# A change to a kernel

A Trainium2 kernel in raw Bass. Each change is traced through the code before it is run; then its result is given, and at the end why.

## The inputs

The reference program's inputs, by name, type and shape:

~~~text
L0_attn_x: float32 [16, 256, 256]
L0_attn_Wk: float32 [256, 256]
L0_attn_Wv: float32 [256, 256]
L0_attn_Wr: float32 [256, 256]
L0_attn_Wo: float32 [256, 256]
L0_attn_tm_k: float32 [1, 1, 256]
L0_attn_tm_v: float32 [1, 1, 256]
L0_attn_tm_r: float32 [1, 1, 256]
L0_attn_time_decay: float32 [256]
L0_attn_time_first: float32 [256]
L0_attn_ln_g: float32 [256]
L0_attn_ln_b: float32 [256]
L0_ffn_weight: float32 [256, 256]
L0_ffn_bias: float32 [256]
L1_attn_Wqa: float32 [256, 192]
L1_attn_q_ln_w: float32 [192]
L1_attn_Wqb: float32 [192, 3072]
L1_attn_Wkva: float32 [256, 128]
L1_attn_kv_ln_w: float32 [64]
L1_attn_Wkvb: float32 [64, 4096]
L1_attn_Wo: float32 [2048, 256]
L1_ffn_wq_gate: int32 [704, 256]
L1_ffn_s_gate: float32 [704]
L1_ffn_wq_up: int32 [704, 256]
L1_ffn_s_up: float32 [704]
L1_ffn_wq_down: int32 [256, 704]
L1_ffn_s_down: float32 [256]
L2_attn_W: float32 [256, 256]
L2_attn_g1: float32 [16]
L2_attn_g2: float32 [16]
L2_attn_g3: float32 [16]
L2_ffn_weight: float32 [256, 256]
L2_ffn_scale: float32 [256]
L2_ffn_expert_masks: float32 [32, 256, 256]
L2_ffn_router_w: float32 [32, 256]
L3_attn_w_qkv: float32 [768, 256]
L3_attn_b_qkv: float32 [768]
L3_attn_w_dense: float32 [256, 256]
L3_attn_b_dense: float32 [256]
L3_ffn_gate_w: float32 [16, 256]
L3_ffn_w_gate: float32 [16, 256, 176]
L3_ffn_w_up: float32 [16, 256, 176]
L3_ffn_w_down: float32 [16, 176, 256]
L3_ffn_sw_gate: float32 [256, 352]
L3_ffn_sw_up: float32 [256, 352]
L3_ffn_sw_down: float32 [352, 256]
~~~

## The kernel

This version passes the check below. Parts that the changes do not touch are left out, as marked.

~~~python
import numpy as np
import concourse.bass as bass
from concourse import mybir
from contextlib import ExitStack, contextmanager
F32 = mybir.dt.float32
BF16 = mybir.dt.bfloat16
I32 = mybir.dt.int32
U32 = mybir.dt.uint32
ALU = mybir.AluOpType
ACT = mybir.ActivationFunctionType
AX = mybir.AxisListType
P = 128
D = 256
DH = D // P
B, T = 16, 256
N = B * T
NT = N // P
# ... lines 18 to 21 left out
        self.eng, self.sem, self.per, self.base, self.n = eng, sem, per, 0, 0
    def start(self, t, at=0):
        self.base, self.n = t * self.per + at, 0
# ... lines 25 to 42 left out
class Core:
    def __init__(self, nc, dram, stack):
        self.nc, self.dram = nc, dram
        self.X = stack.enter_context(nc.sbuf_tensor("X", [P, NT, D], F32))
        self.ident = stack.enter_context(nc.sbuf_tensor("ident", [P, P], F32))
        self.identb = stack.enter_context(nc.sbuf_tensor("identb", [P, P], BF16))
        self.half = stack.enter_context(nc.sbuf_tensor("minus_half", [P, 64], F32))
        self.stats = stack.enter_context(nc.sbuf_tensor("bn_stats", [P, NT, 6], F32))
        self.mean = stack.enter_context(nc.sbuf_tensor("mean", [P, NT], F32))
        self.rstd = stack.enter_context(nc.sbuf_tensor("rstd", [P, NT], F32))
# ... lines 53 to 59 left out
        self.PS = stack.enter_context(nc.psum_tensor("banks", [P, 8, 512], F32))
    @contextmanager
    def stage(self, name):
        nc, sems = self.nc, []
        with ExitStack() as stack:
            def sb(tag, shape, dt=F32):
                return stack.enter_context(nc.sbuf_tensor(f"{name}_{tag}", shape, dt))
# ... lines 67 to 93 left out
        stats_done, own, var_ready, rstd_done = sem("stats"), sem("own"), sem("var"), sem("rstd")
# ... lines 95 to 118 left out
    nc, X, PS = core.nc, core.X, core.PS
# ... lines 120 to 127 left out
    nc, X, PS = core.nc, core.X, core.PS
    START = -1e38
    with core.stage("rw") as (sb, sem):
        W = sb("W", [P, 3, DH, D])
# ... lines 132 to 135 left out
        first = sb("first", [P, DH])
        negdecay = sb("negdecay", [P, DH, T])
        xn = sb("xn", [P, 2, TPB, D])
# ... lines 139 to 141 left out
        ex = sb("ex", [P, 2, 4, DH, T])
# ... lines 143 to 148 left out
        loaded, zeroed, edges, clamped = sem("loaded"), sem("zeroed"), sem("edges"), sem("clamped")
        exp_ready, weights_ready, xn_ready, xn_free = sem("expd"), sem("weights"), sem("xn_ready"), sem("xn_free")
        xt_ps, xt_ready, kvr_ready, r_free, kv_free = sem("xt_ps"), sem("xt_ready"), sem("kvr"), sem("r_free"), sem("kv_free")
        pp_ready, q_ready, args_dve, args_pool = sem("pp_ready"), sem("q_ready"), sem("args_d"), sem("args_p")
        exps_ready, scans_ready, e2v_ready, nd_ready = sem("exps"), sem("scans"), sem("e2v_ready"), sem("nd_ready")
# ... lines 154 to 337 left out
    nc, X, PS = core.nc, core.X, core.PS
# ... lines 339 to 346 left out
        loaded, w_ready, n_ready, ng_ready, rn_ready = (sem(x) for x in ("loaded", "w_ready", "n_ready", "ng_ready", "rn_ready"))
        rt_ps, rt_ready, y_ps, added, own = (sem(x) for x in ("rt_ps", "rt_ready", "y_ps", "added", "own"))
# ... lines 349 to 368 left out
                def add(t, u):
                    dve.wait_ge(y_ps, t + 1)
                    dve.tensor_tensor(out=X[:, bass.ds(t, 1), :], in0=X[:, bass.ds(t, 1), :], in1=PS[:, 2 + u, 0:D],
                                      op=ALU.add).then_inc(added, 1)
# ... lines 373 to 404 left out
                def front(t, u):
                    pe.wait_ge(rn_ready, t + 1)
                    for h in range(DH):
                        last = pe.transpose(PS[:, u, h * P:h * P + P], rn[:, u, h * P:h * P + P], core.ident[:, :])
                    last.then_inc(rt_ps, 1)
# ... lines 410 to 416 left out
def ahead(eng, n, first, body):
    first(0, 0)
    with eng.Fori(0, n // 2 - 1) as i:
        body(2 * i, 0, True)
        body(2 * i + 1, 1, True)
    body(n - 2, 0, True)
    body(n - 1, 1, False)
# ... lines 424 to 432 left out
    nc, X, PS = core.nc, core.X, core.PS
# ... lines 434 to 436 left out
        W = sb("W", [P, DH, D])
# ... lines 438 to 440 left out
        bias = sb("bias", [P, D])
        xn = sb("xn", [P, 2, D])
        xT = sb("xT", [P, 2, DH, P])
        loaded, ones_ready, part_ready, total_ps, w_ready = (sem(x) for x in ("loaded", "ones", "part", "total", "w_ready"))
        own, xn_ready, biased, xt_ps, xt_ready, y_ps, added = (
            sem(x) for x in ("own", "xn_ready", "biased", "xt_ps", "xt_ready", "y_ps", "added"))
# ... lines 447 to 484 left out
                def add(t, u):
                    dve.wait_ge(y_ps, t + 1)
                    dve.wait_ge(biased, t + 1)
                    dve.tensor_tensor(out=X[:, bass.ds(t, 1), :], in0=X[:, bass.ds(t, 1), :], in1=PS[:, 2 + u, 0:D],
                                      op=ALU.add).then_inc(added, 1)
# ... lines 490 to 510 left out
                def front(t, u):
                    pe.wait_ge(xn_ready, t + 1)
                    for h in range(DH):
                        last = pe.transpose(PS[:, u, h * P:h * P + P], xn[:, u, h * P:h * P + P], core.ident[:, :])
                    last.then_inc(xt_ps, 1)
# ... lines 516 to 524 left out
GT = 4
def blocks(hid):
    return [min(P, hid - at) for at in range(0, hid, P)]
def gated_ffn(core, tag, hid, prepare, router=None):
    nc, X, PS = core.nc, core.X, core.PS
# ... lines 530 to 536 left out
        xn = sb("xn", [P, 2, GT, D])
        xT = sb("xT", [P, 2, DH, GT * P])
# ... lines 539 to 542 left out
        xn_ready, xt_ps, xt_ready, gu_ps, silu_ready, h_ready, y_ps, added, lg_ps, lg_ready, n_stored, n_free = (
            sem(x) for x in ("xn_ready", "xt_ps", "xt_ready", "gu_ps", "silu", "h_ready", "y_ps", "added", "lg_ps",
                             "lg_ready", "n_stored", "n_free"))
# ... lines 546 to 656 left out
        load_g, load_u, load_d, own, gate_made = (sem(x) for x in ("load_g", "load_u", "load_d", "own", "gate_made"))
# ... lines 658 to 684 left out
HEADS = 16
NOPE, ROPE, VDIM = 128, 64, 128
QL, KL = 192, 64
# ... lines 688 to 690 left out
def latent_attention(core):
    with ExitStack() as keep:
        def sb(tag, shape, dt=F32):
            return keep.enter_context(core.nc.sbuf_tensor("la_" + tag, shape, dt))
# ... lines 695 to 701 left out
    nc, PS = core.nc, core.PS
# ... lines 703 to 711 left out
        loaded, loaded_o, own, prod_ps, prod_free, prod2_ps, rope_done = (
            sem(x) for x in ("loaded", "loaded_o", "own", "prod_ps", "prod_free", "prod2", "rope"))
# ... lines 714 to 761 left out
def latent_heads(core, q1, q2, out):
    nc, X, PS = core.nc, core.X, core.PS
# ... lines 764 to 769 left out
    with core.stage("lh") as (sb, sem):
# ... lines 771 to 774 left out
        mask = sb("mask", [P, P], BF16)
        xn = sb("xn", [P, TPB, D])
        xT = sb("xT", [P, DH, T])
# ... lines 778 to 787 left out
        KT = sb("KT", [P, 2, T])
# ... lines 789 to 791 left out
        QT = sb("QT", [P, 2, HEADS, T])
        negm = sb("negm", [P, 4])
# ... lines 794 to 797 left out
        rz = sb("rz", [P, 4])
# ... lines 799 to 803 left out
        S = {n: sem(n) for n in names}
        with nc.Block() as block:
# ... lines 806 to 815 left out
                def tokens(b):
                    pe.wait_ge(S["xn_ready"], b + 1)
                    for h in range(DH):
                        for k in range(TPB):
                            last = pe.transpose(PS[:, 5, h * T + k * P:h * T + k * P + P], xn[:, k, h * P:h * P + P],
                                                core.ident[:, :])
                    last.then_inc(S["xt_ps"], 1)
# ... lines 823 to 881 left out
                def output(b, g):
                    for k in range(TPB):
                        last = pe.matmul(PS[:, 7, k * D:k * D + D], oT[:, g % 2, k * P:k * P + P], out[:, g, :],
                                         start=(g == 0 and k == 0), stop=(g == PAIRS - 1 and k == TPB - 1),
                                         skip_group_check=True)
                    if g == PAIRS - 1:
                        last.then_inc(S["y_ps"], 1)
# ... lines 889 to 950 left out
                def finish(b, u):
                    pe.wait_ge(S["ot_ready"], PAIRS * b + PAIRS - 1)
                    turn_latents(b, PAIRS - 1)
                    output(b, PAIRS - 2)
                    pe.wait_ge(S["ot_ready"], PAIRS * b + PAIRS)
                    output(b, PAIRS - 1)
                overlapped(pe, B, first, body, finish)
            @block.scalar
            def _(act):
                link = Chain(act, S["own2"], 2 * TPB)
                def tokens(b):
                    act.wait_ge(S["xt_ps"], b + 1)
                    act.activation(xT[:, :, :], PS[:, 5, :].rearrange("p (h t) -> p h t", h=DH),
                                   ACT.Copy).then_inc(S["xt_ready"], 1)
# ... lines 965 to 979 left out
                def turned(b, u):
                    act.wait_ge(S["qct_ps"], b + 1)
                    act.activation(qc1[:, :], PS[:, 6, 0:T], ACT.Copy)
                    act.activation(qc2[:, :], PS[0:R2, 6, T:2 * T], ACT.Copy).then_inc(S["qct_ready"], 1)
                    act.wait_ge(S["kt_ps"], b + 1)
                    act.activation(KT[:, u, :], PS[:, 5, 0:T], ACT.Copy).then_inc(S["kt_ready"], 1)
# ... lines 986 to 990 left out
                def turn(b, u, i):
                    if i % 2 == 0:
                        k, j = i // 4, i % 4
                        act.wait_ge(S["qt_ps"], 8 * b + i + 1)
                        act.activation(QT[:, u, 4 * j:4 * j + 4, k * P:k * P + P],
                                       PS[:, 5, :].rearrange("p (h t) -> p h t", h=4), ACT.Copy).then_inc(S["qt_a"], 1)
                def exps(b, g):
# ... lines 998 to 1004 left out
                def first(b, u):
# ... lines 1006 to 1014 left out
                def body(b, u, prev, more):
# ... lines 1016 to 1075 left out
            def _(dve):
# ... lines 1077 to 1093 left out
                def turn(b, u, i):
                    if i % 2:
                        k, j = i // 4, i % 4
                        dve.wait_ge(S["qt_ps"], 8 * b + i + 1)
                        dve.tensor_copy(QT[:, u, 4 * j:4 * j + 4, k * P:k * P + P],
                                        PS[:, 6, :].rearrange("p (h t) -> p h t", h=4)).then_inc(S["qt_d"], 1)
                def maxima(b, g):
                    dve.wait_ge(S["s_ps"], PAIRS * b + g + 1)
                    dve.tensor_reduce(out=negm[:, 0:2], in_=PS[:, 0, :].rearrange("p (i t) -> p i t", i=2),
                                      axis=AX.X, op=ALU.max, negate=True)
                    link.start(b, g)
                    link(dve.tensor_reduce(out=negm[:, 2:4], in_=PS[:, 1, 0:T].rearrange("p (i t) -> p i t", i=2),
                                           axis=AX.X, op=ALU.max, negate=True))
                    dve.sem_inc(S["negm_ready"], 1)
                def finish_latents(b, g):
                    dve.wait_ge(S["o_ps"], PAIRS * b + g + 1)
                    o = PS[:, 4, 0:4 * W1].rearrange("p (q i c) -> p q i c", q=2, i=2)
                    dve.reciprocal(out=rz[:, :], in_=o[:, :, :, KL]).then_inc(S["rz_ready"], 1)
# ... lines 1112 to 1118 left out
                def add(b):
                    dve.wait_ge(S["y_ps"], b + 1)
                    t = TPB * b
                    dve.tensor_tensor(out=X[:, bass.ds(t, TPB), :], in0=X[:, bass.ds(t, TPB), :],
                                      in1=PS[:, 7, :].rearrange("p (k d) -> p k d", k=TPB), op=ALU.add).then_inc(S["added"], 1)
                def first(b, u):
                    normalise(b)
                    latents(b, u)
                    for i in range(8):
                        turn(b, u, i)
                    maxima(b, 0)
                def body(b, u, prev, more):
                    for g in range(PAIRS):
                        if g == 0 and more:
                            normalise(b + 1)
                        dve.wait_ge(S["pt_ps"], PAIRS * b + g + 1)
                        dve.tensor_copy(t1[:, g % 2, :, :],
                                        PS[:, 3, 0:T].rearrange("p (i t) -> p i t", i=2)).then_inc(S["pt_d"], 1)
                        if g + 1 < PAIRS:
                            maxima(b, g + 1)
                        elif more:
                            maxima(b + 1, 0)
                        if g == 1 and more:
                            latents(b + 1, 1 - u)
                        if more:
                            for i in TURNS.get(g, ((), ()))[0]:
                                turn(b + 1, 1 - u, i)
                        finish_latents(b, g)
                        if g >= 1:
                            turned_latents(b, g - 1)
                        elif prev:
                            turned_latents(b - 1, PAIRS - 1)
                        if g == 1 and prev:
                            add(b - 1)
                        if more:
                            for i in TURNS.get(g, ((), ()))[1]:
                                turn(b + 1, 1 - u, i)
                def finish(b, u):
                    turned_latents(b, PAIRS - 1)
# ... lines 1158 to 1164 stand in the diff
    at = h * P + P - HD - HD * (h % HPH)
    return padded[:, at:at + P]
def head_masks(pool, link, hmask):
    link(pool.memset(hmask[:, :], 1.0))
    link(pool.affine_select(out=hmask[:, :], in_=hmask[:, :], compare_op=ALU.is_ge, fill=0.0, base=0,
                            pattern=[[-HD, HPH]], channel_multiplier=1))
    link(pool.affine_select(out=hmask[:, :], in_=hmask[:, :], compare_op=ALU.is_ge, fill=0.0, base=HD - 1,
                            pattern=[[HD, HPH]], channel_multiplier=-1))
def mask_keys(pool, KTm, KT, hmask, half, n):
    return pool.tensor_tensor(out=KTm[:, half * HPH:half * HPH + HPH, :],
                              in0=KT[:, half:half + 1, :].broadcast_to([P, HPH, n]),
                              in1=hmask[:, :].rearrange("p (h t) -> p h t", t=1).broadcast_to([P, HPH, n]), op=ALU.mult)
def double_attention(core):
    nc, X, PS = core.nc, core.X, core.PS
    PAIRS = HEADS // 2
    statistics(core, "4", X, LN_EPS)
    with core.stage("da") as (sb, sem):
        WT = sb("WT", [P, DH, D])
        W = sb("W", [P, DH, D])
        g = sb("g", [P, 3, HEADS, HD])
        zero = sb("zero", [P, 2048])
        hmask = sb("hmask", [P, HPH])
        xn = sb("xn", [P, TPB, D])
        xT = sb("xT", [P, DH, T])
        w = sb("w", [P, TPB * HEADS, HD])
        sq = sb("sq", [P, TPB * HEADS, HD])
# ... lines 1191 to 1194 left out
        QT = sb("QT", [P, 2, DH, T])
        KT = sb("KT", [P, DH, T])
        KTm = sb("KTm", [P, 2, HEADS, T])
        negm = sb("negm", [P, 2, 2, TPB])
        z = sb("z", [P, 2, 2, TPB])
        rz = sb("rz", [P, 2, 2, TPB])
        ex = sb("ex", [P, 2, 2, TPB, T])
        diag = sb("diag", [P, 2, 2, TPB, P])
        G = sb("G", [P, 2, 2, TPB, T])
        yT = sb("yT", [P, DH, T])
        S = {n: sem(n) for n in (
            "loaded padded zeroed stored hmade xn_ready xt_ps xt_ready w_ps w_ready sq_ready ms_ready rs_ready n_ready "
            "qk_ready v_ready qt_ps qt_ready kt_ps kt_ready km_ready s_ps negm_ready exp_done diag_ready pt_ps g_ready "
            "y_ps y_ready out_ps added own ownr").split()}
        with nc.Block() as block:
            @block.sync
            def _(sp):
                sp.dma_start(WT[:, :, :], core.dram["W2T"].rearrange("(h p) e -> p h e", p=P)).then_inc(S["loaded"], 16)
                sp.dma_start(W[:, :, :], core.dram["W2"].rearrange("(h p) e -> p h e", p=P)).then_inc(S["loaded"], 16)
# ... lines 1214 to 1220 left out
            def _(pe):
                pe.wait_ge(S["loaded"], 3 * 16)
                def tokens(b):
                    pe.wait_ge(S["xn_ready"], b + 1)
                    for h in range(DH):
                        for k in range(TPB):
                            last = pe.transpose(PS[:, 7, h * T + k * P:h * T + k * P + P], xn[:, k, h * P:h * P + P],
                                                core.ident[:, :])
                    last.then_inc(S["xt_ps"], 1)
                def project(b):
# ... lines 1231 to 1236 left out
                def turn(b, a, ready):
                    for h in range(DH):
                        for k in range(TPB):
                            last = pe.transpose(PS[:, 7, h * T + k * P:h * T + k * P + P], q[:, a, k, h * P:h * P + P],
                                                core.ident[:, :])
                    last.then_inc(ready, 1)
                def output(b):
# ... lines 1244 to 1249 left out
                def scores(b, u, c):
# ... lines 1251 to 1258 left out
                def first(b, u):
# ... lines 1260 to 1268 left out
                def body(b, u, prev, more):
# ... lines 1270 to 1315 left out
                def finish(b, u):
                    pe.wait_ge(S["added"], b)
                    output(b)
                overlapped(pe, B, first, body, finish)
            @block.scalar
            def _(act):
                act.sem_inc(S["y_ready"], 1)
# ... lines 1323 to 1325 left out
                def heads_of(half, b):
                    act.wait_ge(S["y_ps"], 2 * b + half + 1)
                    act.activation(yT[:, half, :], PS[:, 6, 0:T], ACT.Copy).then_inc(S["y_ready"], 1)
                def exps(b, c):
# ... lines 1330 to 1332 left out
                    for i in range(2):
                        for k in range(TPB):
                            last = act.activation(ex[:, w_, i, k, :], PS[:, 2 * w_ + i, k * T:k * T + T], ACT.Exp,
                                                  bias=negm[:, w_, i, k:k + 1], accum_out=z[:, w_, i, k:k + 1])
                    last.then_inc(S["exp_done"], 1)
                def first(b, u):
# ... lines 1339 to 1343 left out
                    for i in range(2):
                        for k in range(TPB):
                            last = act.activation(ex[:, 0, i, k, :], PS[:, i, k * T:k * T + T], ACT.Exp,
                                                  bias=negm[:, 0, i, k:k + 1], accum_out=z[:, 0, i, k:k + 1])
# ... lines 1348 to 1367 left out
                def finish(b, u):
                    heads_of(1, b)
# ... lines 1370 to 1424 left out
                def maxima(b, c):
                    w_ = c % 2
                    dve.wait_ge(S["s_ps"], PAIRS * b + c + 1)
                    dve.tensor_reduce(out=negm[:, w_, :, :].rearrange("p i k -> p (i k)"),
                                      in_=PS[:, 2 * w_:2 * w_ + 2, :].rearrange("p i (k t) -> p (i k) t", k=TPB),
                                      axis=AX.X, op=ALU.max, negate=True).then_inc(S["negm_ready"], 1)
# ... lines 1431 to 1449 left out
                def add(b):
                    dve.wait_ge(S["out_ps"], b + 1)
                    t = TPB * b
                    dve.tensor_tensor(out=X[:, bass.ds(t, TPB), :], in0=X[:, bass.ds(t, TPB), :],
                                      in1=PS[:, 7, :].rearrange("p (k d) -> p k d", k=TPB), op=ALU.add).then_inc(S["added"], 1)
                def first(b, u):
                    normalise(b)
                    squares(b)
                    queries(b)
                    maxima(b, 0)
                    maxima(b, 1)
                    diagonals(b, 0)
# ... lines 1462 to 1480 left out
                def finish(b, u):
                    add(b)
# ... lines 1483 to 1487 left out
def masked_experts(core):
    nc = core.nc
    statistics(core, "5", core.X, LN_EPS)
    with ExitStack() as keep:
        def sb(tag, shape, dt=F32):
            return keep.enter_context(nc.sbuf_tensor("me_" + tag, shape, dt))
# ... lines 1494 to 1505 left out
    nc, X, PS = core.nc, core.X, core.PS
    with core.stage("rl") as (sb, sem):
        R = sb("R", [P, DH, EXPERTS])
        xn = sb("xn", [P, 2, D])
        xT = sb("xT", [P, 2, DH, P])
        loaded, xn_ready, kept, xt_ps, xt_ready, lg_ps, lg_free = (
            sem(x) for x in ("loaded", "xn_ready", "kept", "xt_ps", "xt_ready", "lg_ps", "lg_free"))
# ... lines 1513 to 1535 left out
                def front(t, u):
                    act.wait_ge(xt_ps, t + 1)
                    act.activation(xT[:, u, :, :], PS[:, u, 0:D].rearrange("p (h t) -> p h t", h=DH),
                                   ACT.Copy).then_inc(xt_ready, 1)
# ... lines 1540 to 1546 left out
                def front(t, u):
                    pe.wait_ge(xn_ready, t + 1)
                    for h in range(DH):
                        last = pe.transpose(PS[:, u, h * P:h * P + P], xn[:, u, h * P:h * P + P], core.ident[:, :])
                    last.then_inc(xt_ps, 1)
# ... lines 1552 to 1559 left out
    nc, X, PS = core.nc, core.X, core.PS
# ... lines 1561 to 1566 left out
        before = sb("before", [P, P], BF16)
# ... lines 1568 to 1572 left out
        first = sb("first", [P, NT])
# ... lines 1574 to 1582 left out
        S = {n: sem(n) for n in "made x_stored x_loaded shifted exp_done hot_ready count_ps own table_ready table_stored table_loaded".split()}
# ... lines 1584 to 1677 left out
def expert_tiles(core, rows, slot, expert):
    nc, PS = core.nc, core.PS
    ROUND = 1.5 * 2.0 ** 23
    NB = 4
    with core.stage("et") as (sb, sem):
        wq = sb("wq", [P, DH, D])
        scale = sb("scale", [P, D])
        x = sb("x", [P, NB, D])
        mask = sb("mask", [P, NB, DH, D])
        Wm = sb("Wm", [P, 2, DH, D])
        xT = sb("xT", [P, 2, DH, P])
        y = sb("y", [P, NB, D])
        S = {n: sem(n) for n in "w_loaded own w_ready scattered free wm_ready xt_ps xt_ready y_ps y_read wm_free".split()}
# ... lines 1691 to 1697 left out
        with nc.Block() as block:
# ... lines 1699 to 1723 left out
            def _(dve):
# ... lines 1725 to 1734 left out
                def step(i, k):
                    s = NB * i + k
                    dve.wait_ge(S["xt_ps"], s + 1)
                    dve.tensor_copy(xT[:, k % 2, :, :], PS[:, k % 2, 0:D].rearrange("p (h t) -> p h t", h=DH)).then_inc(S["xt_ready"], 1)
                    dve.wait_ge(S["y_ps"], s + 1)
# ... lines 1740 to 1743 left out
            def _(pe):
                def front(i, k):
                    pe.wait_ge(x_in[k], 16 * i + 16)
                    for h in range(DH):
                        last = pe.transpose(PS[:, k % 2, h * P:h * P + P], x[:, k, h * P:h * P + P], core.ident[:, :])
                    last.then_inc(S["xt_ps"], 1)
                def back(i, k):
                    s = NB * i + k
                    pe.wait_ge(S["xt_ready"], s + 1)
# ... lines 1753 to 1757 left out
                    last.then_inc(S["y_ps"], 1)
# ... lines 1759 to 1763 left out
            def _(act):
# ... lines 1765 to 1767 left out
                def step(i, k):
                    s = NB * i + k
                    act.wait_ge(S["y_ps"], s + 1)
                    act.wait_ge(y_out[k], 16 * i + 16)
                    act.activation(y[:, k, :], PS[:, 2 + k % 2, 0:D], ACT.Copy).then_inc(S["y_read"], 1)
# ... lines 1773 to 1777 left out
def collect_top1(core, rows, slot_x, weight_x, Xc):
    nc, X = core.nc, core.X
    with core.stage("ct") as (sb, sem):
        fetched = [sem(f"fetched{k}") for k in range(4)]
        with nc.Block() as block:
            @block.gpsimd
            def _(pool):
                for t in range(NT):
                    pool.indirect_dma_start(out=rows[:, t, :], out_offset=None, in_=core.slots_y[:, :],
                                            in_offset=bass.IndirectOffsetOnAxis(ap=slot_x[:, t:t + 1], axis=0)).then_inc(fetched[t // 8], 16)
            @block.vector
            def _(dve):
                for k in range(4):
                    dve.wait_ge(fetched[k], 8 * 16)
                    with dve.Fori(8 * k, 8 * k + 8) as t:
                        dve.scalar_tensor_tensor(out=X[:, bass.ds(t, 1), :], in0=rows[:, bass.ds(t, 1), :],
                                                 scalar=weight_x[:, bass.ds(t, 1)], in1=Xc[:, bass.ds(t, 1), :],
                                                 op0=ALU.mult, op1=ALU.add)
def crossed_attention(core):
# ... lines 1797 to 1839 stand in the diff
                link(pool.affine_select(out=m, in_=m, compare_op=ALU.is_ge, fill=-1e30, base=0,
                                        pattern=[[0, G4], [-B, TL], [0, B]], channel_multiplier=1))
# ... lines 1842 to 1847 stand in the diff
                in_pairs(pool, NT, step)
            @block.tensor
# ... lines 1850 to 2032 stand in the diff
SHARED = 352
CAP = P
def routed_experts(core):
    nc = core.nc
    statistics(core, "7", core.X, LN_EPS)
    with ExitStack() as keep:
        def sb(tag, shape, dt=F32):
            return keep.enter_context(nc.sbuf_tensor("re_" + tag, shape, dt))
        R = sb("R", [P, DH, E4])
        logits = sb("logits", [P, NT, E4])
        place = sb("place", [P, E4], I32)
        weight = sb("weight", [P, E4])
# ... lines 2045 to 2052 left out
        loaded, zeroed = sem("loaded"), sem("zeroed")
# ... lines 2054 to 2069 left out
def route_top4(core, logits, place, weight):
    nc, X, PS = core.nc, core.X, core.PS
    C = 6
    with core.stage("r4") as (sb, sem):
# ... lines 2074 to 2106 left out
        S = {n: sem(n) for n in "made shifted exp_done masks_ready chosen_ready rank_ps own tell_ready hit_ready hit_used told_ps x_stored".split()}
        with nc.Block() as block:
# ... lines 2109 to 2134 left out
            def _(pe):
# ... lines 2136 to 2149 left out
                pe.matmul(PS[:, 1, 0:E4 * C], zero[:, :], zero[:, 0:E4 * C], start=False, stop=True,
                          skip_group_check=True).then_inc(S["told_ps"], 1)
# ... lines 2152 to 2232 left out
    nc, PS = core.nc, core.PS
# ... lines 2234 to 2236 left out
        xT = sb("xT", [P, 2, DH, P])
# ... lines 2238 to 2243 left out
        S = {n: sem(n) for n in "w_used g_used xt_ps xt_ready gu_ps silu mid_ready mt_ps mt_ready y_ps y_ready y_free own added copied".split()}
# ... lines 2245 to 2336 left out
        core = Core(nc, dram, stack)
# ... lines 2338 to 2347 left out
        loaded = sem("loaded")
# ... lines 2349 to 2400 left out
    half = lambda w: np.concatenate([w[..., 0::2], w[..., 1::2]], -1)
# ... lines 2402 to 2437 left out
    arrays, dram = {}, {}
# ... lines 2439 to 2441 left out
        dram[name] = nc.dram_tensor(f"in_{name}_dram", a.shape, mybir.dt.from_np(a.dtype), kind="ExternalInput").ap()
# ... lines 2443 to 2450 left out
~~~

## The check

Each version is built for the chip and then run in the instruction-level simulator with its race detector on. The run must end, and the outputs must be finite and agree with the reference within bounds. A version can fail by a data race, a semaphore race, a deadlock, NaN or inf, wrong values, a read of memory that it has not written, or a refusal by the build. The simulator fills memory that was never written with NaN and refuses most reads of bytes that still belong to an earlier tile.

## Change 1, to the kernel above

~~~diff
--- before.py
+++ after.py
@@ -1158,7 +1158,6 @@
                     add(b)
                 overlapped(dve, B, first, body, finish)
 HD = 16
-PAD = 32
 HPH = P // HD
 SLOTS = NT + 32
 def head_window(padded, h):
@@ -1797,43 +1796,46 @@
     nc, X, PS = core.nc, core.X, core.PS
     G4 = 4
     NG4 = HEADS // G4
-    V1 = HD + 1
     statistics(core, "6", X, LN_EPS)
     with core.stage("ca") as (sb, sem):
         W = sb("W", [P, DH, 3 * D])
-        bias = sb("bias", [P, 3, HEADS, HD])
+        bias = sb("bias", [P, 3, D])
         Wo = sb("Wo", [P, DH, D])
         bias_o = sb("bias_o", [P, D])
         mask = sb("mask", [P, G4, TL, B], BF16)
-        xn = sb("xn", [P, 2, D])
-        xT = sb("xT", [P, 2, DH, P])
-        q = sb("q", [P, 2, 2, HEADS, PAD])
-        v = sb("v", [P, 2, HEADS, V1])
-        QT = sb("QT", [P, 2, 2, NG4, P])
+        hmask = sb("hmask", [P, HPH])
+        xn = sb("xn", [P, D])
+        xT = sb("xT", [P, DH, P])
+        qk = sb("qk", [P, 2, D])
+        v = sb("v", [P, 2, HEADS * P + P - HD])
+        QT = sb("QT", [P, 2, DH, P])
+        KT = sb("KT", [P, DH, P])
+        KTm = sb("KTm", [P, 2, HEADS, P])
         negm = sb("negm", [P, 2, G4])
+        z = sb("z", [P, 2, G4])
+        rz = sb("rz", [P, 2, G4])
         ex = sb("ex", [P, 2, G4, P])
-        eT = sb("eT", [P, 2, G4, P])
-        rz = sb("rz", [P, 2, HEADS])
-        y = sb("y", [P, 2, D])
+        diag = sb("diag", [P, 2, G4, P])
+        PT = sb("PT", [P, 2, G4, P])
         yT = sb("yT", [P, 2, DH, P])
         S = {n: sem(n) for n in (
-            "loaded padded scaled masked xn_ready biased xt_ps xt_ready qkv_ps qkv_ready qt_ps qt_a qt_d s_ps negm_ready "
-            "exp_done et_ps et_ready o_ps y_ready yt_ps yt_ready out_ps added own own2 ownm").split()}
+            "loaded padded masked hmade ownm xn_ready biased xt_ps xt_ready qkv_ps qkv_ready qt_ps kt_ps qt_ready kt_ready "
+            "km_ready s_ps negm_ready exp_done diag_ready pt_ps pt_ready y_ps y_ready out_ps added own").split()}
         with nc.Block() as block:
             @block.sync
             def _(sp):
                 sp.dma_start(W[:, :, :], core.dram["w_qkvT"].rearrange("(h p) e -> p h e", p=P)).then_inc(S["loaded"], 16)
-                sp.dma_start(bias[:, :, :, :], core.dram["b_qkv"].rearrange("p (a h d) -> p a h d", a=3, h=HEADS)).then_inc(S["loaded"], 16)
+                sp.dma_start(bias[:, :, :], core.dram["b_qkv"].rearrange("p (a d) -> p a d", a=3)).then_inc(S["loaded"], 16)
                 sp.dma_start(Wo[:, :, :], core.dram["w_denseT"].rearrange("(h p) e -> p h e", p=P)).then_inc(S["loaded"], 16)
                 sp.dma_start(bias_o[:, :], core.dram["b_dense"]).then_inc(S["loaded"], 16)
             @block.gpsimd
             def _(pool):
-                pool.memset(q[:, :, :, :, :], 0.0).then_inc(S["padded"], 1)
-                pool.memset(v[:, :, :, HD:V1], 1.0).then_inc(S["padded"], 1)
+                pool.memset(v[:, :, :], 0.0).then_inc(S["padded"], 1)
+                head_masks(pool, Chain(pool, S["hmade"], 3), hmask)
                 link = Chain(pool, S["ownm"], 4)
                 m = mask[:, :, :, :]
                 link(pool.memset(m, 0.0))
-                link(pool.affine_select(out=m, in_=m, compare_op=ALU.is_ge, fill=-1e4 * HD ** 0.5, base=0,
+                link(pool.affine_select(out=m, in_=m, compare_op=ALU.is_ge, fill=-1e4, base=0,
                                         pattern=[[0, G4], [-B, TL], [-1, B]], channel_multiplier=1))
                 link(pool.affine_select(out=m, in_=m, compare_op=ALU.is_ge, fill=-1e30, base=B - 1,
                                         pattern=[[0, G4], [B, TL], [0, B]], channel_multiplier=-1))
@@ -1842,6 +1844,13 @@
                 pool.sem_inc(S["masked"], 1)
                 pool.wait_ge(S["loaded"], 4 * 16)
                 def step(t, u):
+                    pool.wait_ge(S["kt_ready"], t + 1)
+                    for c in range(NG4):
+                        r = slice(G4 * c % HPH, G4 * c % HPH + G4)
+                        pool.tensor_tensor(out=KTm[:, u, G4 * c:G4 * c + G4, :],
+                                           in0=KT[:, c // 2:c // 2 + 1, :].broadcast_to([P, G4, P]),
+                                           in1=hmask[:, r].rearrange("p (h t) -> p h t", t=1).broadcast_to([P, G4, P]),
+                                           op=ALU.mult).then_inc(S["km_ready"], 1)
                     pool.wait_ge(S["xn_ready"], t + 1)
                     pool.tensor_tensor(out=X[:, bass.ds(t, 1), :], in0=X[:, bass.ds(t, 1), :], in1=bias_o[:, :],
                                        op=ALU.add).then_inc(S["biased"], 1)
@@ -1850,183 +1859,184 @@
             def _(pe):
                 pe.wait_ge(S["loaded"], 4 * 16)
                 pe.wait_ge(S["masked"], 1)
-                def tokens(t, u):
+                def tokens(t):
                     pe.wait_ge(S["xn_ready"], t + 1)
                     for h in range(DH):
-                        last = pe.transpose(PS[:, 0, h * P:h * P + P], xn[:, u, h * P:h * P + P], core.ident[:, :])
+                        last = pe.transpose(PS[:, 5, h * P:h * P + P], xn[:, h * P:h * P + P], core.ident[:, :])
                     last.then_inc(S["xt_ps"], 1)
-                def project(t, u):
+                def project(t):
                     pe.wait_ge(S["xt_ready"], t + 1)
-                    for bank, at, n in ((1, 0, 2 * D), (2, 2 * D, D)):
+                    for bank, at, n in ((6, 0, 2 * D), (7, 2 * D, D)):
                         for h in range(DH):
-                            last = pe.matmul(PS[:, bank, 0:n], xT[:, u, h, :], W[:, h, at:at + n], start=(h == 0), stop=(h == DH - 1))
+                            last = pe.matmul(PS[:, bank, 0:n], xT[:, h, :], W[:, h, at:at + n], start=(h == 0), stop=(h == DH - 1))
                     last.then_inc(S["qkv_ps"], 1)
-                def heads(t, u):
+                def heads(t):
                     pe.wait_ge(S["qkv_ready"], t + 1)
-                    for a in range(2):
-                        for c in range(NG4):
-                            last = pe.transpose(PS[:, 1 + a, c * P:c * P + P], q[:, u, a, G4 * c:G4 * c + G4, :], core.ident[:, :])
-                        last.then_inc(S["qt_ps"], 1)
+                    for a, ready in ((1, S["kt_ps"]), (0, S["qt_ps"])):
+                        for h in range(DH):
+                            last = pe.transpose(PS[:, 5, (a * DH + h) * P:(a * DH + h) * P + P], qk[:, a, h * P:h * P + P],
+                                                core.ident[:, :])
+                        last.then_inc(ready, 1)
                 def scores(t, u, c):
-                    w = c % 2
-                    pe.wait_ge(S["exp_done"], NG4 * t + c + 1)
-                    pe.matmul(PS[:, 3 + w, :], core.identb[:, :], mask[:, :, :, :], start=True, stop=False, skip_group_check=True)
-                    r = slice(c * PAD, c * PAD + PAD)
-                    for i in range(G4):
-                        last = pe.matmul(PS[:, 3 + w, i * P:i * P + P], QT[r, u, 0, i, :], QT[r, u, 1, i, :],
-                                         start=False, stop=(i == G4 - 1), skip_group_check=True)
-                    last.then_inc(S["s_ps"], 1)
-                def turn(t, u, c):
-                    w = c % 2
-                    pe.wait_ge(S["exp_done"], NG4 * t + c + 3)
-                    pe.wait_ge(S["et_ready"], NG4 * t + c + 1)
-                    for i in range(G4):
-                        last = pe.transpose(PS[:, 5 + w, i * P:i * P + P], ex[:, w, i, :], core.ident[:, :])
-                    last.then_inc(S["et_ps"], 1)
-                def mix(t, u, c):
-                    w = c % 2
-                    pe.wait_ge(S["et_ready"], NG4 * t + c + 3)
                     if c == 0:
-                        pe.wait_ge(S["added"], t + 1)
-                    for i in range(G4):
-                        h = G4 * i + c
-                        last = pe.matmul(PS[:, 7, h * V1:h * V1 + V1], eT[:, w, i, :], v[:, u, h, :], start=True, stop=True)
-                    if c == NG4 - 1:
-                        last.then_inc(S["o_ps"], 1)
+                        pe.wait_ge(S["qt_ready"], t + 1)
+                    pe.wait_ge(S["km_ready"], NG4 * t + c + 1)
+                    pe.matmul(PS[:, c % 2, :], core.identb[:, :], mask[:, :, :, :], start=True, stop=False)
+                    pe.matmul(PS[:, c % 2, :], QT[:, u, c // 2, :], KTm[:, u, G4 * c:G4 * c + G4, :],
+                              start=False, stop=True).then_inc(S["s_ps"], 1)
                 def output(t, u):
-                    pe.wait_ge(S["y_ready"], t + 2)
-                    for h in range(DH):
-                        last = pe.transpose(PS[:, 7, h * P:h * P + P], y[:, u, h * P:h * P + P], core.ident[:, :])
-                    last.then_inc(S["yt_ps"], 1)
-                    pe.wait_ge(S["yt_ready"], t + 1)
+                    pe.wait_ge(S["y_ready"], 2 * t + 3)
                     for h in range(DH):
                         last = pe.matmul(PS[:, 7, 0:D], yT[:, u, h, :], Wo[:, h, :], start=(h == 0), stop=(h == DH - 1))
                     last.then_inc(S["out_ps"], 1)
-                def front(t, u):
-                    tokens(t, u)
-                    project(t, u)
-                    heads(t, u)
-                def body(t, u, more):
-                    pe.wait_ge(S["qt_a"], t + 1)
-                    pe.wait_ge(S["qt_d"], t + 1)
-                    if more:
-                        tokens(t + 1, 1 - u)
+                def first(t, u):
+                    tokens(t)
+                    project(t)
+                    heads(t)
                     scores(t, u, 0)
-                    scores(t, u, 1)
-                    if more:
-                        project(t + 1, 1 - u)
-                    turn(t, u, 0)
-                    scores(t, u, 2)
-                    mix(t, u, 0)
-                    if more:
-                        heads(t + 1, 1 - u)
-                    turn(t, u, 1)
-                    scores(t, u, 3)
-                    mix(t, u, 1)
-                    for c in (2, 3):
-                        turn(t, u, c)
-                        mix(t, u, c)
+                def body(t, u, prev, more):
+                    for c in range(NG4):
+                        n, w = NG4 * t + c, c % 2
+                        if c + 1 < NG4:
+                            scores(t, u, c + 1)
+                        elif more:
+                            scores(t + 1, 1 - u, 0)
+                        if c == 0 and more:
+                            tokens(t + 1)
+                        if c == 1 and more:
+                            heads(t + 1)
+                        if c == 2 and prev:
+                            output(t - 1, 1 - u)
+                        pe.wait_ge(S["diag_ready"], n + 1)
+                        for i in range(G4):
+                            last = pe.matmul(PS[:, 2 + w, i * P:i * P + P], ex[:, w, i, :], diag[:, w, i, :],
+                                             start=True, stop=True)
+                        last.then_inc(S["pt_ps"], 1)
+                        if c == 0 and more:
+                            if prev:
+                                pe.wait_ge(S["added"], t - 1 + 1)
+                            project(t + 1)
+                        if c % 2 == 0:
+                            pe.wait_ge(S["y_ready"], 2 * t + c // 2 + 1)
+                        pe.wait_ge(S["pt_ready"], n + 1)
+                        for i in range(G4):
+                            h = G4 * c + i
+                            last = pe.matmul(PS[:, 4, 0:P], head_window(v[:, u, :], h), PT[:, w, i, :],
+                                             start=(h % HPH == 0), stop=(h % HPH == HPH - 1))
+                        if c % 2:
+                            last.then_inc(S["y_ps"], 1)
+                def finish(t, u):
+                    pe.wait_ge(S["added"], t + 1)
                     output(t, u)
-                ahead(pe, NT, front, body)
+                overlapped(pe, NT, first, body, finish)
             @block.scalar
             def _(act):
-                act.sem_inc(S["exp_done"], 2)
-                def tokens(t, u):
+                act.sem_inc(S["y_ready"], 1)
+                def tokens(t):
                     act.wait_ge(S["xt_ps"], t + 1)
-                    act.activation(xT[:, u, :, :], PS[:, 0, 0:D].rearrange("p (h t) -> p h t", h=DH),
+                    act.activation(xT[:, :, :], PS[:, 5, 0:D].rearrange("p (h t) -> p h t", h=DH),
                                    ACT.Copy).then_inc(S["xt_ready"], 1)
                 def heads(t, u):
-                    act.wait_ge(S["qt_ps"], 2 * t + 1)
-                    act.activation(QT[:, u, 0, :, :], PS[:, 1, :].rearrange("p (c t) -> p c t", c=NG4),
-                                   ACT.Copy).then_inc(S["qt_a"], 1)
+                    act.wait_ge(S["kt_ps"], t + 1)
+                    act.wait_ge(S["qt_ps"], t + 1)
+                    act.activation(KT[:, :, :], PS[:, 5, D:2 * D].rearrange("p (h t) -> p h t", h=DH),
+                                   ACT.Copy).then_inc(S["kt_ready"], 1)
+                    act.activation(QT[:, u, :, :], PS[:, 5, 0:D].rearrange("p (h t) -> p h t", h=DH),
+                                   ACT.Copy, scale=HD ** -0.5).then_inc(S["qt_ready"], 1)
                 def exps(t, c):
                     w = c % 2
                     act.wait_ge(S["negm_ready"], NG4 * t + c + 1)
                     for i in range(G4):
-                        last = act.activation(ex[:, w, i, :], PS[:, 3 + w, i * P:i * P + P], ACT.Exp,
-                                              bias=negm[:, w, i:i + 1], scale=HD ** -0.5)
+                        last = act.activation(ex[:, w, i, :], PS[:, w, i * P:i * P + P], ACT.Exp,
+                                              bias=negm[:, w, i:i + 1], accum_out=z[:, w, i:i + 1])
                     last.then_inc(S["exp_done"], 1)
-                def front(t, u):
-                    tokens(t, u)
+                def heads_of(half, t, u):
+                    act.wait_ge(S["y_ps"], 2 * t + half + 1)
+                    act.activation(yT[:, u, half, :], PS[:, 4, 0:P], ACT.Copy).then_inc(S["y_ready"], 1)
+                def first(t, u):
+                    tokens(t)
                     heads(t, u)
-                def body(t, u, more):
-                    if more:
-                        tokens(t + 1, 1 - u)
                     exps(t, 0)
-                    exps(t, 1)
-                    exps(t, 2)
-                    if more:
-                        heads(t + 1, 1 - u)
-                    exps(t, 3)
-                    act.wait_ge(S["yt_ps"], t + 1)
-                    act.activation(yT[:, u, :, :], PS[:, 7, 0:D].rearrange("p (h t) -> p h t", h=DH),
-                                   ACT.Copy).then_inc(S["yt_ready"], 1)
-                ahead(act, NT, front, body)
+                def body(t, u, prev, more):
+                    for c in range(NG4):
+                        if c == 0 and prev:
+                            heads_of(1, t - 1, 1 - u)
+                        if c == 2:
+                            heads_of(0, t, u)
+                        if c == 0 and more:
+                            tokens(t + 1)
+                        act.wait_ge(S["pt_ps"], NG4 * t + c + 1)
+                        act.activation(PT[:, c % 2, :, :], PS[:, 2 + c % 2, :].rearrange("p (i t) -> p i t", i=G4),
+                                       ACT.Copy).then_inc(S["pt_ready"], 1)
+                        if c == 1 and more:
+                            heads(t + 1, 1 - u)
+                        if c + 1 < NG4:
+                            exps(t, c + 1)
+                        elif more:
+                            exps(t + 1, 0)
+                def finish(t, u):
+                    heads_of(1, t, u)
+                overlapped(act, NT, first, body, finish)
             @block.vector
             def _(dve):
-                link, link2 = Chain(dve, S["own"], NG4), Chain(dve, S["own2"], 1)
+                link = Chain(dve, S["own"], NG4)
                 dve.sem_inc(S["added"], 1)
-                dve.sem_inc(S["et_ready"], 2)
-                dve.sem_inc(S["y_ready"], 1)
                 dve.wait_ge(S["loaded"], 4 * 16)
-                dve.wait_ge(S["padded"], 2)
-                def tokens(t, u):
-                    dve.tensor_scalar(out=xn[:, u, :], in0=X[:, bass.ds(t, 1), :], scalar1=core.mean[:, bass.ds(t, 1)],
+                dve.wait_ge(S["padded"], 1)
+                def tokens(t):
+                    dve.tensor_scalar(out=xn[:, :], in0=X[:, bass.ds(t, 1), :], scalar1=core.mean[:, bass.ds(t, 1)],
                                       scalar2=core.rstd[:, bass.ds(t, 1)], op0=ALU.subtract,
                                       op1=ALU.mult).then_inc(S["xn_ready"], 1)
                 def project(t, u):
                     dve.wait_ge(S["qkv_ps"], t + 1)
-                    dve.tensor_tensor(out=q[:, u, :, :, 0:HD],
-                                      in0=PS[:, 1, :].rearrange("p (a h d) -> p a h d", a=2, h=HEADS),
-                                      in1=bias[:, 0:2, :, :], op=ALU.add)
-                    dve.tensor_tensor(out=v[:, u, :, 0:HD], in0=PS[:, 2, 0:D].rearrange("p (h d) -> p h d", h=HEADS),
-                                      in1=bias[:, 2, :, :], op=ALU.add).then_inc(S["qkv_ready"], 1)
-                def heads(t, u):
-                    dve.wait_ge(S["qt_ps"], 2 * t + 2)
-                    dve.tensor_copy(QT[:, u, 1, :, :], PS[:, 2, :].rearrange("p (c t) -> p c t", c=NG4)).then_inc(S["qt_d"], 1)
-                def front(t, u):
-                    tokens(t, u)
-                    project(t, u)
-                    heads(t, u)
+                    dve.tensor_tensor(out=qk[:, :, :], in0=PS[:, 6, :].rearrange("p (a d) -> p a d", a=2),
+                                      in1=bias[:, 0:2, :], op=ALU.add)
+                    own = v[:, u, 0:HEADS * P].rearrange("p (h c) -> p h c", h=HEADS)[:, :, P - HD:P]
+                    dve.tensor_tensor(out=own, in0=PS[:, 7, 0:D].rearrange("p (h d) -> p h d", h=HEADS),
+                                      in1=bias[:, 2, :].rearrange("p (h d) -> p h d", h=HEADS),
+                                      op=ALU.add).then_inc(S["qkv_ready"], 1)
                 def maxima(t, c):
+                    dve.wait_ge(S["s_ps"], NG4 * t + c + 1)
+                    dve.tensor_reduce(out=negm[:, c % 2, :], in_=PS[:, c % 2, :].rearrange("p (i t) -> p i t", i=G4),
+                                      axis=AX.X, op=ALU.max, negate=True).then_inc(S["negm_ready"], 1)
+                def diagonals(t, c):
                     w = c % 2
-                    dve.wait_ge(S["s_ps"], NG4 * t + c + 1)
-                    link(dve.tensor_reduce(out=negm[:, w, :], in_=PS[:, 3 + w, :].rearrange("p (i t) -> p i t", i=G4),
-                                           axis=AX.X, op=ALU.max, negate=True))
-                    dve.tensor_scalar(out=negm[:, w, :], in0=negm[:, w, :], scalar1=HD ** -0.5, scalar2=None,
-                                      op0=ALU.mult).then_inc(S["negm_ready"], 1)
-                def turned(t, c):
-                    w = c % 2
-                    dve.wait_ge(S["et_ps"], NG4 * t + c + 1)
-                    dve.tensor_copy(eT[:, w, :, :], PS[:, 5 + w, :].rearrange("p (i t) -> p i t", i=G4)).then_inc(S["et_ready"], 1)
-                def body(t, u, more):
-                    if more:
-                        tokens(t + 1, 1 - u)
-                    link.start(t)
-                    maxima(t, 0)
-                    maxima(t, 1)
-                    if more:
-                        project(t + 1, 1 - u)
-                    turned(t, 0)
-                    maxima(t, 2)
-                    if more:
-                        heads(t + 1, 1 - u)
-                    turned(t, 1)
-                    maxima(t, 3)
-                    turned(t, 2)
-                    turned(t, 3)
-                    o = PS[:, 7, 0:HEADS * V1].rearrange("p (h d) -> p h d", h=HEADS)
-                    dve.wait_ge(S["o_ps"], t + 1)
-                    link2.start(t)
-                    link2(dve.reciprocal(out=rz[:, u, :], in_=o[:, :, HD]))
-                    dve.tensor_tensor(out=y[:, u, :].rearrange("p (h d) -> p h d", h=HEADS), in0=o[:, :, 0:HD],
-                                      in1=rz[:, u, :].rearrange("p (h d) -> p h d", d=1).broadcast_to([P, HEADS, HD]),
-                                      op=ALU.mult).then_inc(S["y_ready"], 1)
+                    dve.wait_ge(S["exp_done"], NG4 * t + c + 1)
+                    link.start(t, c)
+                    link(dve.reciprocal(out=rz[:, w, :], in_=z[:, w, :]))
+                    for i in range(G4):
+                        last = dve.tensor_scalar(out=diag[:, w, i, :], in0=core.ident[:, :], scalar1=rz[:, w, i:i + 1],
+                                                 scalar2=None, op0=ALU.mult)
+                    last.then_inc(S["diag_ready"], 1)
+                def add(t):
                     dve.wait_ge(S["out_ps"], t + 1)
                     dve.wait_ge(S["biased"], t + 1)
                     dve.tensor_tensor(out=X[:, bass.ds(t, 1), :], in0=X[:, bass.ds(t, 1), :], in1=PS[:, 7, 0:D],
                                       op=ALU.add).then_inc(S["added"], 1)
-                ahead(dve, NT, front, body)
+                def first(t, u):
+                    tokens(t)
+                    project(t, u)
+                    maxima(t, 0)
+                    diagonals(t, 0)
+                def body(t, u, prev, more):
+                    for c in range(NG4):
+                        if c == 0 and more:
+                            tokens(t + 1)
+                        if c + 1 < NG4:
+                            maxima(t, c + 1)
+                        elif more:
+                            maxima(t + 1, 0)
+                        if c == 2 and prev:
+                            add(t - 1)
+                        if c + 1 < NG4:
+                            diagonals(t, c + 1)
+                        elif more:
+                            diagonals(t + 1, 0)
+                        if c == 0 and more:
+                            project(t + 1, 1 - u)
+                def finish(t, u):
+                    add(t)
+                overlapped(dve, NT, first, body, finish)
 E4 = 16
 TOP = 4
 INTER = 176
~~~

### Trace

1. Hunks in order.
- `PAD` is removed.
- The tiles of `crossed_attention` change. `q`, `eT`, `y` and the V1 layout go. `hmask`, `qk`, a padded `v`, single-buffered `KT`, `xn` and `xT`, two-slot `QT` and `KTm`, and `z`, `rz`, `diag` and `PT` come in. The semaphore list is renamed.
- The bias DMA view changes to `a d`.
- Pool zeroes all of `v`, builds `hmask`, fills the mask with -1e4, and makes four `KTm` products per tile counted by `km_ready`.
- PE is rewritten: scores in banks 0/1, turned probabilities in 2/3, mix in 4, transposes in 5, projections in 6/7.
- ACT adds the KT/QT copies, `exps` with `accum_out=z`, PT copies and `heads_of`.
- DVE's `project`, now into `qk`/`v`, and `maxima` are rewritten, and DVE adds `diagonals` and `add`. Loops move from `ahead` to `overlapped`.

2. Names and shapes. `PAD`'s only printed uses were inside the replaced code. `v` has 16*128+112 = 2160 columns per slot. `head_window` for h=15 starts at 15*128+112-112 = 1920 and ends at 2048, in bounds. For h=8 it starts at 1136 and ends at 1264; head 8's own data sits at 1136..1151, and head 9's begins at 1264, just outside. Each window therefore holds one head's 16 columns at offset 16*(h%8). The zeros come from `pool.memset(v...)`, and DVE waits `padded` 1 before its first write, so the layout holds.

3. Arithmetic. QT carries `scale=HD ** -0.5`. The mask fill drops from -1e4*4 to -1e4 and `exps` no longer scales, so the scores are consistent. `ex` as stationary times `diag` as moving gives [key, query] with each query divided by its own z. `v` window transposed times PT gives [dim, query], the layout `output` needs in `yT`. Bank 4 starts at h=0 and h=8 and stops at 7 and 15. Bank 0/1 groups start with the mask product over all 512 columns. GpSimd operands are all SBUF. The values agree.

4. Does the y handshake balance? `y_ready` starts at 1, and `heads_of(0,t)` makes it 2t+2, `heads_of(1,t)` 2t+3. Mix at c=0 waits 2t+1, at c=2 waits 2t+2, and output waits 2t+3. For t=0 these are 1, 2, 3; for t=31 they are 63, 64, 65. Bank 4 is thus overwritten only after its reader.

5. Bank 7 is shared by `project` and `output`. In body(t), project(t+1) waits `added` t, which means add(t-2) is done. Then heads(t+1) waits `qkv_ready` t+2, so DVE has read bank 7 before output(t-1) at c=2. Project(t+2) waits `added` t+1, covering add(t-1). In finish(31) the wait is 32, which is add(30). No conflict is left here.

6. Banks 0 to 3 with `ex`, `diag`, `PT`, `negm`, `z`. scores(n+1) overwrites the bank of n-1, and PE waited `diag_ready` n in the prior step, which follows exps(n-1). PE writes bank 2+w for n after waiting `pt_ready` n-1, the reader of n-2. ACT writes `ex` for n+1 after `pt_ps` n+1, so the matmuls of n-1 have finished. DVE rewrites negm for n+1 after waiting `exp_done` n. `z` and `diag` follow by the same `diag_ready`/`pt_ps` chain. All are ordered.

7. Bank 5, `xn`, `xT`, `qk`, `v`. tokens(t+1) writes bank 5 after scores(t,0) waited `qt_ready` t+1, the later of ACT's two reads; the KT copy is covered by `km_ready` through `kt_ready`. ACT waits both `kt_ps` and `qt_ps` before reading, so it cannot collide with the Q transposes. DVE rewrites `xn` after `qkv_ps` t+1 and `qk` after `qkv_ps` t+2, each behind the PE readers. The Trainium skill's tensor-engine page has matmuls start and complete in program order, which carries those waits. `v[1-u]` is last read in body(t-1), before project(t+1).

8. Now `KT`, single-buffered. The reader is Pool's step(t), four products reading `KT[:, c // 2:c // 2 + 1, :]`, each incrementing `km_ready`; c=3 makes it 4t+4 and reads half 1. The writer is ACT's heads(t+1) in body(t) at c=1: `act.activation(KT[:, :, :], PS[:, 5, D:2 * D]...)`, writing both halves. Does anything hold that write until the fourth product is done?
ACT waits `kt_ps` and `qt_ps` t+2. PE issues heads(t+1) at c=1, right after `scores(t, u, c + 1)` with c+1 = 2, whose wait is 4t+2+1 = 4t+3. For t=0, heads(1) follows `km_ready` 3, while the fourth product yields 4. `scores(0, 0, 3)`, the first to wait for 4, comes at c=2, after heads(1).

9. Is there another path? PE's wait inside heads(t+1) is `qkv_ready` t+2, from DVE project(t+1), which waits only `qkv_ps` and follows diagonals(t,1). ACT's preceding `pt_ps` 4t+2 comes from `diag_ready` 4t+2, from exps(t,1), from `s_ps` 4t+2, needing `km_ready` 4t+2. Pool's later signal `biased` t+1 follows the fourth product, but only add(t) waits for it, in the next body or finish. `kt_ready` goes from ACT to Pool and says nothing about this read finishing. `xn_ready` is a DVE signal. So no semaphore path joins Pool's c=3 read of KT[1] to ACT's write. In a middle trip, t=10, ACT may write with `km_ready` at 43 while product 44 still reads. The same gap occurs for every t from 0 to 30; the last tile has no successor.

10. `KTm` has two slots. Pool step(t+2) waits `kt_ready` t+3, after PE heads(t+2) in body(t+1), behind every score of t. `QT[1-u]` is likewise rewritten after scores(t-1). `yT` slots are rewritten only after output(t-2) ran in body(t-1).

11. Deadlock check at t=0. PE scores(0,1) needs `km_ready` 2. tokens(1) needs `xn_ready` 2, the first thing DVE does in its body. ACT tokens(1) precedes its `pt_ps` wait as PE's tokens precede it. DVE reaches project(1) after diagonals(0,1), which rests on scores(0,1). At c=3, scores(1,0) needs `km_ready` 5, and Pool's step(0) needs only `kt_ready` 1 and `xn_ready` 1 before step(1). At t=1, c=2, output(0) needs `y_ready` 3, given by ACT at c=0. No cycle appears. `overlapped`, `in_pairs` and the body of `Chain` are left out; their uses fit the printed call forms.

12. Weighing. Values, counts and progress hold in the printed lines. The open fault is Pool's fourth KT read against ACT's next KT write, missing an order by one `km_ready` count. The chain through PE, ACT and DVE may be long enough that Pool usually finishes first, but timing is no ordering, and a race detector should report it. The forecast is a data race on `KT`, first possible in body(0).

Verdict before the run: it fails with a data race (chance of passing: 14 in 100).

### Result

The version failed with a data race.

~~~text
RaceCondition: Single-core race (core 0)
WRITE(ca_KT) without proper synchronization with prior op READ(ca_KT) which is Pool instruction #724, but this WRITE is only synchronized with Pool instructions through #723.
Prior Instruction I-8932 :  PL TensorTensor out=[dt.float32@ca_KTm_set+1536:[[4096, 128], [1, 512]]] in=[dt.float32@ca_KT_set+128:[[256, 128], [0, 4], [1, 128]], dt.float32@ca_hmask_set+4:[[8, 128], [1, 4], [0, 128]]] op=AluOpType.mult  update:S[ca_km_ready]++1
Current Instruction I-9335 : ACT Activation wait:S[ca_qt_ps]>=2 out=[dt.float32@ca_KT_set:[[256, 128], [1, 256]]] in=[dt.float32@banks_set+2816:[[4096, 128], [1, 256]], 0, 1, 0] func=ActivationFunctionType.Copy  update:S[ca_kt_ready]++1
~~~

## Trying a fix

Steps 8 and 9 found it. Pool #724 reads `ca_KT_set+128`, half 1, with `hmask` at +4: the c=3 product. ACT's `qt_ps` >= 2 marks `heads(1)`, ordered only through #723, the c=2 product. Its `KT` write needs `km_ready` 4, generally `NG4 * t` in `heads(t, u)`.

~~~diff
--- before.py
+++ after.py
@@ -1938,4 +1938,5 @@
                                    ACT.Copy).then_inc(S["xt_ready"], 1)
                 def heads(t, u):
+                    act.wait_ge(S["km_ready"], NG4 * t)
                     act.wait_ge(S["kt_ps"], t + 1)
                     act.wait_ge(S["qt_ps"], t + 1)
~~~

`heads(t, u)` now follows all four products of every earlier tile. For tile 0 the wait is for 0; for tile 31 it is for 124. Pool's products need only `kt_ready` and earlier Pool work, so no cycle forms, and the next `km_ready` increment follows ACT's wait through `kt_ready`. No space is added. The remaining risk is a fault in later bodies that the stop in body(0) hid; the recounted handshakes of the other tiles and banks hold. Chance of passing: 88 in 100.

The patched version passed the check.

The run confirms that one wait in ACT's `heads` closes the race and that the loops still end with values in bounds; it was not run on a chip. The patch cures the fault and keeps the whole change. It gives up one overlap: both copies of `heads(t + 1)`, `QT` included, now wait for Pool's fourth product of tile t. A PE wait for the same count before its `heads(t + 1)` would order it too, but was not run.

## Why change 1 failed

The rule is in the message: a write must be ordered after the prior read.

Before the change Pool read no keys. PE read them from `QT[r, u, 1, i, :]`, which had a slot per tile parity, and the copy for tile t + 2 into the same slot waited for transposes that PE issued after its scores of tile t. The change gave the keys one slot and a reader on another engine.

A chip is exposed too. The Trainium skill's overview page calls unsynchronised concurrent access a real hazard, and a late Pool read would multiply tile 1's keys into tile 0's `KTm`. How often that happens was not measured.

The trace in hindsight. The forecast was right, by the right cause. Steps 8 and 9 decided it, and both hold: the first compared the counts, and the second closed the other paths.

Step 1 is false where it has `rz` and "two-slot `QT`" "come in": the old code already had `rz`, as `[P, 2, HEADS]`, and it was only reshaped to `[P, 2, G4]`. The old `QT` already had two slots, as `[P, 2, 2, NG4, P]`.

Other recounted numbers hold: 2160 columns, 63, 64 and 65 for `y_ready`, 43 against 44 at t = 10. The patched version, whose only difference is one wait, settles the values and the deadlock doubt for the simulator. Step 11 leaned on the left-out `overlapped`, `in_pairs` and `Chain`.

To carry over. When a pipelined rewrite leaves a buffer with one slot and several counted reads per tile, compare the count awaited before the next tile's write with the count of the last read, since a wait on an earlier product leaves the later reads unordered unless another chain of waits covers them.
